# A change to a kernel

A Trainium2 kernel in raw Bass. Each change is traced through the code before it is run; then its result is given, and at the end why.

## The inputs

From the reference program:

~~~python
kernel_name = 'mk_xattn_ffn_d1_seqx_r4_9fed02'
~~~

The reference program's inputs, by name, type and shape:

~~~text
x: float32 [2, 1024, 256]
ctx_1024: float32 [2, 77, 256]
L0_xattn_Wq: float32 [256, 512]
L0_xattn_Wk: float32 [256, 512]
L0_xattn_Wv: float32 [256, 512]
L0_xattn_Wo: float32 [512, 256]
L0_xattn_bo: float32 [256]
L0_ffn_Wg: float32 [16, 256]
L0_ffn_We_gate: float32 [16, 128, 256]
L0_ffn_We_up: float32 [16, 128, 256]
L0_ffn_We_down: float32 [16, 256, 128]
L0_ffn_Ws_gate: float32 [512, 256]
L0_ffn_Ws_up: float32 [512, 256]
L0_ffn_Ws_down: float32 [256, 512]
L0_ffn_Wsg: float32 [1, 256]
~~~

## The kernel

This version passes the check below. Parts that the changes do not touch are left out, as marked.

~~~python
from contextlib import ExitStack
import concourse.bass as bass
from concourse import mybir
ALU = mybir.AluOpType
ACT = mybir.ActivationFunctionType
AX = mybir.AxisListType.X
F32 = mybir.dt.float32
BF16 = mybir.dt.bfloat16
I32 = mybir.dt.int32
# ... lines 10 to 16 stand in the diff
MASKED = -3.0e38
def build(nc, x, ctx_t, wk, wv, wq_t, wo, bo, w_router, w_expert, w_shared_in, w_shared_out, out):
    B, N, D = x.shape
    KD = D // P
    INNER = wk.shape[1]
    PAIRS = INNER // P
    M = ctx_t.shape[1] // B
    H = 2 * PAIRS
    HM = H * M
    HALF = HM // 2
    HH = H // 2
    KEYS = [min(P, HM - c) for c in range(0, HM, P)]
    KC = len(KEYS)
    SCALE = float(INNER // H) ** -0.5
    TB = N // P
    T = B * TB
    E = w_expert.shape[0]
    EW = w_expert.shape[2]
    NR = w_router.shape[1]
    SJ = w_shared_out.shape[0] // P
    SHID = SJ * P
    G4 = 4
# ... lines 39 to 46 stand in the diff
        def psum(name, shape):
            return ctx.enter_context(nc.psum_tensor(name, shape, F32))
# ... lines 49 to 60 stand in the diff
        we_sb = sb("we_sb", [P, E, EW])
# ... lines 62 to 68 stand in the diff
        rstd1 = sb("rstd1", [P, T])
        newton1 = sb("newton1", [P, T])
# ... lines 71 to 78 left out
        xn2 = sb("xn2", [P, 2, D])
# ... lines 80 to 94 left out
        picked = sb("picked", [P, T, E], BF16)
        picked_t = sb("picked_t", [P, E], BF16)
# ... lines 97 to 102 stand in the diff
        counts = sb("counts", [P, E])
        ntiles = sb("ntiles", [P, E])
        base = sb("base", [P, E])
        base_end = sb("base_end", [P, E])
        base_row = sb("base_row", [P, E])
        past = sb("past", [1, ET, E])
        ewf = sb("ewf", [1, ET])
        expert_off = sb("expert_off", [1, ET], I32)
        posf = sb("posf", [P, 2, T])
        pos = sb("pos", [P, 2, T], U32)
# ... lines 113 to 117 left out
        quad = psum("quad", [P, 2, 2, BANK])
        turned = psum("turned", [P, 2, BANK])
        result = psum("result", [P, 2, BANK])
        turned_flat = turned[:, :, :].rearrange("p a n -> p (a n)")
        result_x = result[:, 0, 0:D]
        vt_sb = scratch[:, :].rearrange("p (j b c) -> p j b c", j=PAIRS, b=B)
        second = scratch[:, 0:T * D].rearrange("p (t d) -> p t d", t=T)
        g_sb = folded[:, 0:B * KD * HM].rearrange("p (b k n) -> p b k n", b=B, k=KD)
        vo_sb = folded[:, B * KD * HM:].rearrange("p (b c n) -> p b c n", b=B, c=KC)
        at = [0]
        def part(n, size):
# ... lines 129 to 161 stand in the diff
            return (turned if j < 2 else result)[:, j % 2, 0:B * M]
        def vo_ps(n):
# ... lines 164 to 181 stand in the diff
            sp.dma_start(ctx_sb[:, :, :], ctx_t.rearrange("(k p) m -> p k m", p=P)).then_inc(S["kv_w_in"], 16)
            sp.dma_start(wk_sb[:, :, :], wk.rearrange("(k p) n -> p k n", p=P)).then_inc(S["kv_w_in"], 16)
            sp.dma_start(wqt_sb[:, :, :], wq_t.rearrange("(j p) n -> p j n", p=P)).then_inc(S["wq_in"], 16)
            sp.dma_start(wv_sb[:, :, :], wv.rearrange("(k p) n -> p k n", p=P)).then_inc(S["wv_in"], 16)
            sp.dma_start(wo_sb[:, :, :], wo.rearrange("(j p) n -> p j n", p=P)).then_inc(S["wo_in"], 16)
# ... lines 187 to 221 stand in the diff
                b, tb = t // TB, t % TB
                sp.dma_start(out_rows[:, b, tb - 1:tb + 1, :], x_all[:, t - 1:t + 1, :]).then_inc(S["out_stored"], 16)
            sp.wait_ge(S["out_stored"], 16 * (T // 2))
        @block.gpsimd
        def _(pool):
            link = [0]
            def linked(ins):
                link[0] += 1
                ins.then_inc(S["pool_link"], 1)
# ... lines 231 to 244 stand in the diff
                for s in range(NEWTON):
                    pool.tensor_tensor(w, y, y, ALU.mult)
                    if s == 0:
                        pool.tensor_scalar(hv, v, -0.5, None, ALU.mult)
                    pool.drain()
                    pool.tensor_scalar(w, w, hv, 1.5, ALU.mult, ALU.add)
                    pool.drain()
                    last = pool.tensor_tensor(y, y, w, ALU.mult)
                    if s < NEWTON - 1:
                        pool.drain()
                last.then_inc(S["rstd2_set"], 1)
            def normalize(t, par):
                pool.wait_ge(S["recip_set"], t + 1)
# ... lines 258 to 274 stand in the diff
            for t in range(LOOP1, T + 1):
                step(t, t % 2, True)
            linked(pool.iota(rank_first[:, :], pattern=[[-1, E]], base=E, channel_multiplier=0,
                             allow_small_or_imprecise_dtypes=True))
            pool.iota(step_rows[:, :], pattern=[[P, T]], base=0, channel_multiplier=0,
                      allow_small_or_imprecise_dtypes=True).then_inc(S["consts_set"], 1)
            pool.iota(tile_no[:, :], pattern=[[1, ET]], base=0, channel_multiplier=0,
                      allow_small_or_imprecise_dtypes=True).then_inc(S["consts_set"], 1)
            linked(pool.memset(before[:, :, :], 1.0))
            linked(pool.memset(earlier[:, :], 1.0))
            pool.memset(ones[:, :], 1.0).then_inc(S["consts_set"], 1)
            pool.affine_select(out=before[:, :, :], in_=before[:, :, :], compare_op=ALU.is_gt, fill=0.0, base=0,
                               pattern=[[1, E], [-1, E]], channel_multiplier=0).then_inc(S["consts_set"], 1)
            pool.affine_select(out=earlier[:, :], in_=earlier[:, :], compare_op=ALU.is_gt, fill=0.0, base=0,
# ... lines 289 to 307 stand in the diff
            def kv_t(w, ps_of, ready):
                for j in range(PAIRS):
                    for k in range(KD):
                        last = mm(ps_of(j), w[:, k, j * P:(j + 1) * P], ctx_sb[:, k, :],
                                  start=(k == 0), stop=(k == KD - 1))
                    last.then_inc(ready, 1)
            def fold_q(n):
# ... lines 315 to 320 left out
                for j in range(PAIRS):
                    c = (j % 2) * 2 * M
                    last = mm(g_ps(n)[:, j // 2, c:c + 2 * M], wqt_sb[:, j, k * P:(k + 1) * P],
                              kt_sb[:, j, b, :, :].rearrange("p a m -> p (a m)"), start=True, stop=True)
                last.then_inc(S["g_in_ps"], 1)
            def fold_o(b):
                for c in range(KC):
                    n = b * KC + c
                    if n >= 2:
# ... lines 330 to 337 stand in the diff
                if not static or t >= 3:
                    pe.wait_ge(S["pt_set_dve"], t - 2)
                if static and 1 <= t < 3:
                    pe.wait_ge(S["xt_set"], t)
                for k in range(KD):
                    last = transpose(turned[:, 1, (k + 1) * P:(k + 2) * P], xn1[:, par, k * P:(k + 1) * P], ident[:, :])
                last.then_inc(S["xt_in_ps"], 1)
            def scores(t, par, static=False):
                pe.wait_ge(S["xt_set"], t + 1)
                if not static or t >= 2:
                    pe.wait_ge(S["shifted"], t - 1)
                for half in range(2):
                    for k in range(KD):
                        last = mm(quad[:, par, half, 0:HALF], xt[:, par, k, :],
                                  g_sb[:, t // TB, k, half * HALF:(half + 1) * HALF],
                                  start=(k == 0), stop=(k == KD - 1))
                last.then_inc(S["scores_in_ps"], 1)
            def turn_probs(t, par, static=False):
# ... lines 356 to 360 left out
                for c in range(KC):
                    last = transpose(turned_flat[0:KEYS[c], c * P:(c + 1) * P], probs[:, par, c * P:c * P + KEYS[c]], ident[:, :])
                last.then_inc(S["pt_in_ps"], 1)
            def attend(t, par, static=False):
# ... lines 365 to 368 left out
                for c in range(KC):
                    last = mm(result_x, pt_sb[0:KEYS[c], c, :], vo_sb[0:KEYS[c], t // TB, c, :],
                              start=(c == 0), stop=(c == KC - 1))
                last.then_inc(S["attn_in_ps"], 1)
            def turn_xn2(t, par, static=False):
                pe.wait_ge(S["xn2_set"], t + 1)
                if not static or t >= 1:
                    pe.wait_ge(S["xn2t_set"], t)
                for k in range(KD):
                    last = transpose(result[:, 1, k * P:(k + 1) * P], xn2[:, par, k * P:(k + 1) * P], ident[:, :])
                last.then_inc(S["xn2t_in_ps"], 1)
            pe.wait_ge(S["kv_w_in"], 32)
            kv_t(wk_sb, lambda j: quad[:, j // 2, j % 2, 0:B * M], S["kt_in_ps"])
            pe.wait_ge(S["wv_in"], 16)
            kv_t(wv_sb, vt_ps, S["vt_in_ps"])
            pe.wait_ge(S["wq_in"], 16)
# ... lines 385 to 390 left out
            turn_x(1, 1, True)
            pe.wait_ge(S["g_set_dve"], KD)
# ... lines 393 to 398 stand in the diff
            fold_q(3)
            pe.wait_ge(S["g_set_dve"], B * KD)
# ... lines 401 to 405 left out
            def step(t, par, static=False):
                turn_probs(t, par, static)
                if not static or t + 2 < T:
                    scores(t + 2, par, static)
# ... lines 410 to 422 stand in the diff
                pe.wait_ge(S["xn2t_set"], G4 * (g + 1))
                if g == 0:
                    pe.wait_ge(S["shifted"], T)
                if g >= 2:
                    pe.wait_ge(S["lt_set"], g - 1)
                for k in range(KD):
                    last = mm(quad[0:NR, 0, g % 2, :], wr_sb[:, k, :], x2t_all[:, k, g * GT:(g + 1) * GT],
                              start=(k == 0), stop=(k == KD - 1))
                last.then_inc(S["lt_in_ps"], 1)
            for g in range(T // G4):
                pe.wait_ge(S["lt_set"], g + 1)
                for t in range(G4 * g, G4 * (g + 1)):
                    last = transpose(turned[:, 0, t * SCORE_W:t * SCORE_W + NR], lt_sb[:, t * P:(t + 1) * P], ident[0:NR, 0:NR])
            last.then_inc(S["logits_in_ps"], 1)
            def shared_in(g):
                for j in range(SJ):
                    n = g * SJ + j
                    if n >= 2:
                        pe.wait_ge(S["hs_set"], n - 1)
                    for half, ready in ((0, S["gate_in_ps"]), (1, S["up_in_ps"])):
                        for k in range(KD):
                            c = half * SHID + j * P
                            last = mm(quad[:, j % 2, half, :], wsi_sb[:, k, c:c + P], x2t_all[:, k, g * GT:(g + 1) * GT],
                                      start=(k == 0), stop=(k == KD - 1))
                        last.then_inc(ready, 1)
            def shared_out(g):
                pe.wait_ge(S["hs_set"], (g + 1) * SJ)
                for t in range(G4):
                    n = g * G4 + t
                    if n >= 2:
                        pe.wait_ge(S["shared_added"], n - 1)
                    for j in range(SJ):
                        last = mm(result[:, t % 2, 0:D], hs[:, g % 2, j, t * P:(t + 1) * P], wso_sb[:, j, :],
                                  start=(j == 0), stop=(j == SJ - 1))
                    last.then_inc(S["down_in_ps"], 1)
            pe.wait_ge(S["ws_in"], 32)
# ... lines 459 to 462 left out
            mm(ranks, earlier[:, :], picked[:, :, :].rearrange("p t e -> p (t e)"), start=True, stop=False)
            for t in range(T - 1):
                later = T - 1 - t
                last = mm(turned[:, 1, (t + 1) * E:T * E].rearrange("p (t e) -> p t e", e=E), ones[:, :],
                          picked[:, t, :].unsqueeze(1).to_broadcast([P, later, E]), start=False, stop=(t == T - 2))
            last.then_inc(S["ranks_in_ps"], 1)
            pe.wait_ge(S["picked_t_set"], 1)
# ... lines 470 to 526 stand in the diff
            copy = nc.scalar.copy
            x_rows = rows(x)
# ... lines 529 to 535 stand in the diff
                for a in range(2):
                    q = slice(a * P // 2, (a + 1) * P // 2)
                    at = (2 * j + a) * M
                    copy(vt_sb[q, j, :, at:at + M],
                         vt_ps(j)[q, :].rearrange("p (b m) -> p b m", b=B)).then_inc(S["vt_set"], 1)
            def g_out(n):
                act.wait_ge(S["g_in_ps"], n + 1)
                copy(g_sb[:, n // KD, n % KD, HALF:HM], g_ps(n)[:, 1, 0:HALF]).then_inc(S["g_set_act"], 1)
            def xt_out(t, par, static=False):
                act.wait_ge(S["xt_in_ps"], t + 1)
                if not static or t >= 2:
                    act.wait_ge(S["scores_in_ps"], t - 1)
                copy(xt[:, par, :, :].rearrange("p k c -> p (k c)"), turned[:, 1, P:P + D]).then_inc(S["xt_set"], 1)
            def vo_out(n):
                act.wait_ge(S["vo_in_ps"], n + 1)
                b, c = n // KC, n % KC
                copy(vo_sb[0:KEYS[c], b, c, :], vo_ps(n)[0:KEYS[c], :]).then_inc(S["vo_set"], 1)
# ... lines 553 to 567 left out
            def pt_out(t):
                act.wait_ge(S["pt_in_ps"], t + 1)
                copy(pt_sb[:, 0:KC - 1, :].rearrange("p c k -> p (c k)"), turned[:, 0, :]).then_inc(S["pt_set_act"], 1)
            def xn2t_out(t):
                act.wait_ge(S["xn2t_in_ps"], t + 1)
                copy(x2t_all[:, :, bass.ds(t * P, P)],
                     result[:, 1, 0:KD * P].rearrange("p (k c) -> p k c", k=KD)).then_inc(S["xn2t_set"], 1)
            def step(t, par, static=False):
                pt_out(t)
                if not static or t + 1 < T:
# ... lines 578 to 590 stand in the diff
                copy(lt_sb[:, g * GT:(g + 1) * GT], quad[0:NR, 0, g % 2, :]).then_inc(S["lt_set"], 1)
            def shared_tanh(n):
# ... lines 593 to 595 left out
                nc.scalar.activation(th[:, n % 2, :], quad[:, n % 2, 0, :], ACT.Tanh, scale=0.5).then_inc(S["tanh_set"], 1)
            shared_tanh(0)
# ... lines 598 to 604 stand in the diff
                if not static or t >= 2:
                    act.wait_ge(S["gu_in_ps"], t - 1)
                copy(xst[:, par, :, :].rearrange("p k c -> p (k c)"), turned[:, par, 0:D]).then_inc(S["xst_set"], 1)
            def expert_tanh(t, par, static=False):
                act.wait_ge(S["gu_in_ps"], t + 1)
                if not static or t >= 2:
# ... lines 611 to 640 stand in the diff
            v = nc.vector
            link = [0]
            def linked(ins):
                link[0] += 1
                ins.then_inc(S["dve_link"], 1)
                dve.wait_ge(S["dve_link"], link[0])
            dve.wait_ge(S["blocks_cleared"], 1)
            for j in range(PAIRS):
                dve.wait_ge(S["kt_in_ps"], j + 1)
                for a in range(2):
                    q = slice(a * P // 2, (a + 1) * P // 2)
                    v.tensor_copy(kt_sb[q, j, :, a, :],
                                  quad[q, j // 2, j % 2, 0:B * M].rearrange("p (b m) -> p b m", b=B)).then_inc(S["kt_set"], 1)
# ... lines 654 to 683 left out
                v.tensor_reduce(mx, s4, AX, ALU.max).then_inc(S["max_found"], 1)
# ... lines 685 to 689 left out
            def sums(t, par, static=False):
                dve.wait_ge(S["exps_set"], t + 1)
                v.tensor_reduce(ssum[:, par, :], probs[:, par, :].rearrange("p (h m) -> p h m", h=H), AX,
                                ALU.add).then_inc(S["summed"], 1)
                dve.wait_ge(S["summed"], t + 1)
                v.reciprocal(srec[:, par, :], ssum[:, par, :]).then_inc(S["recip_set"], 1)
# ... lines 696 to 705 left out
            norm1(G4, T)
            def pt_out(t):
                dve.wait_ge(S["pt_in_ps"], t + 1)
# ... lines 709 to 715 stand in the diff
                v.bn_stats(stats2[:, :], x_all[:, t, :]).then_inc(S["stats2_set"], 1)
                apart(dve)
                dve.wait_ge(S["stats2_set"], t + 1)
                v.bn_aggr(moments2[:, par, :], stats2[:, :]).then_inc(S["moments2_set"], 1)
                va, y, w = (z[:, par:par + 1] for z in (var2, rstd2, newton2))
                dve.wait_ge(S["moments2_set"], t + 1)
                v.tensor_scalar(va, moments2[:, par, 1:2], LN_EPS, None, ALU.add).then_inc(S["var2_set"], 1)
                dve.wait_ge(S["var2_set"], 2 * t + 1)
                v.tensor_scalar(w.bitcast(I32), va.bitcast(I32), 1, None, ALU.logical_shift_right).then_inc(S["var2_set"], 1)
                dve.wait_ge(S["var2_set"], 2 * t + 2)
                v.tensor_scalar(y.bitcast(I32), w.bitcast(I32), -1.0, float(RSQRT_MAGIC), ALU.mult,
                                ALU.add).then_inc(S["guess2_set"], 1)
            def apply2(t, par, static=False):
                dve.wait_ge(S["rstd2_set"], t + 1)
                if not static or t >= 2:
                    dve.wait_ge(S["xn2t_in_ps"], t - 1)
                    dve.wait_ge(xn2_saved[par], 8 * (t - par))
                v.tensor_scalar(xn2[:, par, :], x_all[:, t, :], moments2[:, par, 0:1], rstd2[:, par:par + 1],
                                ALU.subtract, ALU.mult).then_inc(S["xn2_set"], 1)
            def step(t, par, static=False):
                if not static or t + 1 < T:
                    shift(t + 1, 1 - par, static)
                if not static or t < T:
# ... lines 739 to 754 stand in the diff
            first_rank = rank_first[:, :].unsqueeze(1).to_broadcast([P, T, E])
            dve.wait_ge(S["logits_in_ps"], 1)
            linked(v.tensor_copy(lg[:, :, :], turned[:, 0, 0:T * SCORE_W].rearrange("p (t n) -> p t n", n=SCORE_W)[:, :, 0:NR]))
            dve.wait_ge(S["consts_set"], 5)
            def choose(l, top, oh):
                linked(v.tensor_reduce(top, l, AX, ALU.max))
                linked(v.tensor_tensor(eq[:, :, :], l, te(top), ALU.is_equal))
                linked(v.tensor_tensor(eq[:, :, :], eq[:, :, :], first_rank, ALU.mult))
# ... lines 763 to 768 left out
            v.tensor_tensor(picked[:, :, :], oh1[:, :, :], oh2[:, :, :], ALU.add).then_inc(S["picked_set"], 1)
# ... lines 770 to 772 left out
            def shared_h(n):
                g, j = n // SJ, n % SJ
                dve.wait_ge(S["tanh_set"], n + 1)
                v.scalar_tensor_tensor(ga[:, n % 2, :], th[:, n % 2, :], 1.0, quad[:, j % 2, 0, :], ALU.add,
                                       ALU.mult).then_inc(S["ga_set"], 1)
                dve.wait_ge(S["ga_set"], n + 1)
                dve.wait_ge(S["up_in_ps"], n + 1)
                if g >= 2:
                    dve.wait_ge(S["down_in_ps"], (g - 1) * G4)
                v.tensor_tensor(hs[:, g % 2, j, :], ga[:, n % 2, :], quad[:, j % 2, 1, :], ALU.mult).then_inc(S["hs_set"], 1)
# ... lines 783 to 797 left out
            v.tensor_copy(pos[:, :, :], posf[:, :, :]).then_inc(S["pos_set"], 1)
            linked(v.tensor_tensor(base_end[:, :], base[:, :], ntiles[:, :], ALU.add))
            linked(v.tensor_tensor(past[:, :, :], base_end[0:1, :].unsqueeze(1).to_broadcast([1, ET, E]),
                                   tile_no[:, :].unsqueeze(2).to_broadcast([1, ET, E]), ALU.is_le))
            linked(v.tensor_reduce(ewf[:, :], past[:, :, :], AX, ALU.add))
            linked(v.tensor_scalar(ewf[:, :], ewf[:, :], float(E - 1), float(EW), ALU.min, ALU.mult))
            v.tensor_copy(expert_off[:, :], ewf[:, :]).then_inc(S["experts_set"], 1)
            dve.wait_ge(S["egap_set"], 1)
            linked(v.tensor_scalar(gap[:, :], egap[:, :], 2.0, 2.0, ALU.mult, ALU.add))
            linked(v.reciprocal(w12[:, 0, :], gap[:, :]))
# ... lines 808 to 820 stand in the diff
                v.scalar_tensor_tensor(ega[:, par, :], eth[:, par, :], 1.0, quad[:, 0, par, 0:P], ALU.add,
# ... lines 822 to 825 left out
                v.tensor_tensor(eh[:, par, :], ega[:, par, :], quad[:, 0, par, P:2 * P], ALU.mult).then_inc(S["eh_set"], 1)
            def eht_out(t, par, static=False):
                dve.wait_ge(S["eht_in_ps"], t + 1)
                if not static or t >= 2:
                    dve.wait_ge(S["y_in_ps"], t - 1)
# ... lines 831 to 862 stand in the diff
    import numpy as np
# ... lines 864 to 867 left out
    B, N, D = x.shape
    M = c.shape[1]
    gate, up, down = a["L0_ffn_We_gate"], a["L0_ffn_We_up"], a["L0_ffn_We_down"]
    E, HID, _ = gate.shape
    KD = D // P
# ... lines 873 to 897 left out
~~~

## The check

Each version is built for the chip and then run in the instruction-level simulator with its race detector on. The run must end, and the outputs must be finite and agree with the reference within bounds. A version can fail by a data race, a semaphore race, a deadlock, NaN or inf, wrong values, a read of memory that it has not written, or a refusal by the build. The simulator fills memory that was never written with NaN and refuses most reads of bytes that still belong to an earlier tile.

## Change 1, to the kernel above

~~~diff
--- before.py
+++ after.py
@@ -10,7 +10,8 @@
 U32 = mybir.dt.uint32
 P = 128
 BANK = 512
-RING = 4
+XS_RING = 8
+YS_RING = 4
 LN_EPS = 1e-5
 RSQRT_MAGIC = 0x5F3759DF
 NEWTON = 3
@@ -39,8 +40,9 @@
     GT = G4 * P
     ET = 2 * T + E - 1
     SCORE_W = NR + 1
-    xs_dram = nc.dram_tensor("tokens_by_expert", (ET * P, D), F32, kind="Internal").ap()
-    ys_dram = nc.dram_tensor("results_by_expert", (ET * P, D), F32, kind="Internal").ap()
+    XW = D + 4
+    xs_dram = nc.dram_tensor("tokens_by_expert", (ET * P, XW), F32, kind="Internal").ap()
+    results_dram = nc.dram_tensor("results", (2 * T * P + P, D), F32, kind="Internal").ap()
     with ExitStack() as ctx:
         def sb(name, shape, dt=F32):
             return ctx.enter_context(nc.sbuf_tensor(name, shape, dt))
@@ -49,12 +51,13 @@
         def sem(name):
             return ctx.enter_context(nc.semaphore(name))
         x_all = sb("x_all", [P, T, D])
-        xn2_all = sb("xn2_all", [P, T, D])
+        xn2_all = sb("xn2_all", [P, T, XW])
         x2t_all = sb("x2t_all", [P, KD, T * P])
         scratch = sb("scratch", [P, PAIRS * B * KC * P])
         ctx_sb = sb("ctx_sb", [P, KD, B * M])
         attn_w = sb("attn_w", [P, 4, KD * INNER])
-        bo_sb = sb("bo_sb", [P, D])
+        bo_sb = sb("bo_sb", [1, D])
+        head0 = sb("head0", [1, P])
         kt_sb = sb("kt_sb", [P, PAIRS, B, 2, M])
         folded = sb("folded", [P, B * KD * HM + B * KC * D])
         wr_sb = sb("wr_sb", [P, KD, NR])
@@ -62,7 +65,7 @@
         wsi_sb = sb("wsi_sb", [P, KD, 2 * SHID])
         wso_sb = sb("wso_sb", [P, SJ, D])
         ident = sb("ident", [P, P])
-        zeros = sb("zeros", [P, D])
+        filler = sb("filler", [P, XW])
         stats = sb("stats", [P, T, 6])
         moments1 = sb("moments1", [P, T, 2])
         var1 = sb("var1", [P, T])
@@ -97,6 +100,8 @@
         earlier = sb("earlier", [P, P], BF16)
         ones = sb("ones", [P, P], BF16)
         rank_first = sb("rank_first", [P, E])
+        result_row = sb("result_row", [P, T], I32)
+        send_row = sb("send_row", [P, XS_RING], I32)
         step_rows = sb("step_rows", [P, T])
         before = sb("before", [P, E, E])
         tile_no = sb("tile_no", [1, ET])
@@ -129,33 +134,33 @@
             view = folded[:, at[0]:at[0] + n * size].rearrange("p (n c) -> p n c", n=n)
             at[0] += n * size
             return view
-        xs, ys = part(RING, D), part(RING, D)
+        xs, ys = part(XS_RING, XW), part(YS_RING, D)
         xst = part(2, KD * P).rearrange("p n (k c) -> p n k c", k=KD)
         eth, ega, eh, eht = part(2, P), part(2, P), part(2, P), part(2, P)
-        first = xn2_all
+        first = xn2_all[:, :, 0:D]
         lt_sb = scratch[0:NR, 0:T * P]
         wk_sb = attn_w[:, 0, :].rearrange("p (k n) -> p k n", k=KD)
         wv_sb = attn_w[:, 1, :].rearrange("p (k n) -> p k n", k=KD)
         wqt_sb = attn_w[:, 2, :].rearrange("p (j n) -> p j n", j=PAIRS)
         wo_sb = attn_w[:, 3, :].rearrange("p (j n) -> p j n", j=PAIRS)
         hs = attn_w[:, :, :].rearrange("p a (b n) -> p (a b) n", n=GT).rearrange("p (g j) n -> p g j n", g=2)
-        names = """kv_w_in wv_in wq_in wo_in bo_in wr_in ws_in we_in zero_filled zeros_set blocks_cleared
+        names = """kv_w_in wv_in wq_in wo_in bo_in wr_in ws_in we_in rows_filled filler_set blocks_cleared
             ident_cleared ident_set kt_in_ps kt_set vt_in_ps vt_set g_in_ps g_set_dve g_set_act vo_in_ps vo_set
             dve_link pool_link consts_set
-            xn1_set x_biased xt_in_ps xt_set scores_in_ps max_found shifted exps_set summed recip_set probs_set
+            xn1_set xt_in_ps xt_set scores_in_ps max_found shifted exps_set summed recip_set probs_set
             pt_in_ps pt_set_act pt_set_dve attn_in_ps x2_set stats2_set moments2_set var2_set guess2_set
             rstd2_set xn2_set xn2t_in_ps xn2t_set
             lt_in_ps lt_set logits_in_ps picked_set picked_t_set ranks_in_ps counts_in_ps gaps_set egap_set tgate_set
-            pos_set experts_set weights_set scattered
+            pos_set experts_set weights_set scattered first_sent rows_set head0_set
             gate_in_ps up_in_ps tanh_set ga_set hs_set down_in_ps shared_added
             xst_in_ps xst_set gu_in_ps eth_set ega_set eh_set eht_in_ps eht_set y_in_ps ys_set
             first_added combined out_stored""".split()
         S = {n: sem(n) for n in names}
         x_in = [sem(f"x_in{c}") for c in range(T // G4)]
         xn2_saved = [sem(f"xn2_saved{c}") for c in range(2)]
-        xs_in = [sem(f"xs_in{c}") for c in range(RING)]
-        ys_stored = [sem(f"ys_stored{c}") for c in range(RING)]
-        gathered = [sem(f"gathered{t}") for t in range(T)]
+        xs_in = [sem(f"xs_in{c}") for c in range(XS_RING)]
+        ys_sent = [sem(f"ys_sent{c}") for c in range(YS_RING)]
+        results_in = [sem(f"results_in{q}") for q in range(T // G4)]
         def g_ps(n):
             return quad[:, n, :, :] if n < KD else result[:, :, :]
         def vt_ps(j):
@@ -164,18 +169,22 @@
             return (turned if n % 2 else result)[:, 0, 0:D]
         def rows(ap):
             return ap.rearrange("b (p t) d -> p b t d", p=P)
-        LOOP0, LOOP1 = 2, T - 4
+        LOOP0, LOOP1 = 4, T - 4
         def tile_loop(eng, body):
             with eng.Fori(0, (LOOP1 - LOOP0) // 2) as i:
                 for c in range(2):
                     body(i * 2 + (LOOP0 + c), c)
-        ELOOP = (ET - 3) // RING * RING
-        def expert_loop(eng, body):
-            with eng.Fori(0, ELOOP // RING) as i:
-                for c in range(RING):
-                    body(i * RING + c, c, i)
+        ELOOP = (ET - 3) // XS_RING * XS_RING
+        def expert_steps(eng, step):
+            for t in range(XS_RING):
+                step(t, t, 0, t // YS_RING, True)
+            with eng.Fori(1, ELOOP // XS_RING) as i:
+                for c in range(XS_RING):
+                    step(i * XS_RING + c, c, i, i * (XS_RING // YS_RING) + c // YS_RING, False)
+            for t in range(ELOOP, ET):
+                step(t, t % XS_RING, t // XS_RING, t // YS_RING, True)
         def apart(eng):
-            eng.wait_ge(S["zeros_set"], 1)
+            eng.wait_ge(S["filler_set"], 1)
         block = ctx.enter_context(nc.Block())
         @block.sync
         def _(sp):
@@ -187,35 +196,39 @@
             sp.dma_start(wr_sb[:, :, :], w_router.rearrange("(k p) n -> p k n", p=P)).then_inc(S["wr_in"], 16)
             sp.dma_start(wsi_sb[:, :, :], w_shared_in.rearrange("(k p) n -> p k n", p=P)).then_inc(S["ws_in"], 16)
             sp.dma_start(wso_sb[:, :, :], w_shared_out.rearrange("(j p) n -> p j n", p=P)).then_inc(S["ws_in"], 16)
-            sp.wait_ge(S["zeros_set"], 1)
+            sp.wait_ge(S["filler_set"], 2)
             sp.dma_start(xs_dram.rearrange("(r p) d -> p r d", p=P),
-                         zeros[:, :].unsqueeze(1).to_broadcast([P, ET, D])).then_inc(S["zero_filled"], 16)
+                         filler[:, :].unsqueeze(1).to_broadcast([P, ET, XW])).then_inc(S["rows_filled"], 16)
             sp.dma_start(we_sb[:, :, :], w_expert.rearrange("e p n -> p e n")).then_inc(S["we_in"], 16)
             def save(t, par):
                 sp.wait_ge(S["xn2_set"], t + 1)
-                sp.dma_start(xn2_all[:, t, :], xn2[:, par, :]).then_inc(xn2_saved[par], 16)
+                sp.dma_start(xn2_all[:, t, 0:D], xn2[:, par, :]).then_inc(xn2_saved[par], 16)
             for t in range(LOOP0):
                 save(t, t % 2)
             tile_loop(sp, save)
             for t in range(LOOP1, T):
                 save(t, t % 2)
             sp.wait_ge(S["scattered"], 16 * 2 * T)
-            for t in range(RING):
+            for t in range(XS_RING):
                 sp.dma_start(xs[:, t, :], xs_dram[t * P:(t + 1) * P, :]).then_inc(xs_in[t], 16)
-            def load(t, slot):
-                sp.wait_ge(S["xst_in_ps"], t + 1)
-                sp.dma_start(xs[:, slot, :], xs_dram[bass.ds((t + RING) * P, P), :]).then_inc(xs_in[slot], 16)
-            def store(t, slot):
-                sp.wait_ge(S["ys_set"], t + 1)
-                sp.dma_start(ys_dram[bass.ds(t * P, P), :], ys[:, slot, :]).then_inc(ys_stored[slot], 16)
-            with sp.Fori(0, ELOOP // RING - 1) as i:
-                for c in range(RING):
-                    load(i * RING + c, c)
-                    store(i * RING + c, c)
-            for t in range(ELOOP - RING, ET):
-                if t + RING < ET:
-                    load(t, t % RING)
-                store(t, t % RING)
+            def load(t, c, i, r, static):
+                if not static or t + XS_RING < ET:
+                    sp.wait_ge(ys_sent[c % YS_RING], (r + 1) * 16)
+                    sp.dma_start(xs[:, c, :], xs_dram[bass.ds((t + XS_RING) * P, P), :]).then_inc(xs_in[c], 16)
+            for t in range(XS_RING):
+                load(t, t, 0, t // YS_RING, True)
+            with sp.Fori(1, ELOOP // XS_RING - 1) as i:
+                for c in range(XS_RING):
+                    load(i * XS_RING + c, c, i, i * (XS_RING // YS_RING) + c // YS_RING, False)
+            for t in range(ELOOP - XS_RING, ET):
+                load(t, t % XS_RING, t // XS_RING, t // YS_RING, True)
+            for slot in range(YS_RING):
+                sp.wait_ge(ys_sent[slot], 16 * len(range(slot, ET, YS_RING)))
+            for q in range(T // G4):
+                for c, buf in enumerate((first, second)):
+                    sp.dma_start(buf[:, q * G4:(q + 1) * G4, :],
+                                 results_dram[c * T * P:(c + 1) * T * P, :].rearrange("(p t) d -> p t d", p=P)[
+                                     :, q * G4:(q + 1) * G4, :]).then_inc(results_in[q], 16)
             out_rows = rows(out)
             for t in range(1, T, 2):
                 sp.wait_ge(S["combined"], t + 1)
@@ -231,14 +244,17 @@
                 pool.wait_ge(S["pool_link"], link[0])
             pool.memset(kt_sb[:, :, :, :, :], 0.0).then_inc(S["blocks_cleared"], 1)
             pool.memset(ident[:, :], 0.0).then_inc(S["ident_cleared"], 1)
-            pool.memset(zeros[:, :], 0.0).then_inc(S["zeros_set"], 1)
+            pool.memset(filler[:, :], 0.0).then_inc(S["filler_set"], 1)
             pool.wait_ge(S["ident_cleared"], 1)
             pool.affine_select(out=ident[:, :], in_=ident[:, :], compare_op=ALU.not_equal, fill=1.0, base=0,
                                pattern=[[-1, P]], channel_multiplier=1).then_inc(S["ident_set"], 1)
             pool.memset(scratch[:, :], 0.0).then_inc(S["blocks_cleared"], 1)
-            def bias(t):
-                pool.wait_ge(S["xn1_set"], t + 1)
-                pool.tensor_tensor(x_all[:, t, :], x_all[:, t, :], bo_sb[:, :], ALU.add).then_inc(S["x_biased"], 1)
+            linked(pool.memset(head0[:, :], 0.0))
+            pool.memset(head0[:, 0:M], 1.0).then_inc(S["head0_set"], 1)
+            pool.wait_ge(S["filler_set"], 1)
+            pool.iota(filler[:, D:D + 1].bitcast(I32), pattern=[[0, 1]], base=2 * T * P,
+                      channel_multiplier=1).then_inc(S["filler_set"], 1)
+            pool.iota(result_row[:, :], pattern=[[1, T]], base=0, channel_multiplier=T).then_inc(S["rows_set"], 1)
             def newton(t, par):
                 v, hv, y, w = (z[:, par:par + 1] for z in (var2, half2, rstd2, newton2))
                 pool.wait_ge(S["guess2_set"], t + 1)
@@ -258,17 +274,12 @@
                 p3 = probs[:, par, :].rearrange("p (h m) -> p h m", h=H)
                 pool.tensor_tensor(p3, p3, srec[:, par, :].unsqueeze(2).to_broadcast([P, H, M]),
                                    ALU.mult).then_inc(S["probs_set"], 1)
-            pool.wait_ge(S["bo_in"], 16)
-            for t in range(3):
-                bias(t)
             normalize(0, 0)
             def step(t, par, static=False):
-                if not static or t + 3 < T:
-                    bias(t + 3)
-                if not static or t >= 1:
-                    newton(t - 1, 1 - par)
                 if not static or t + 1 < T:
                     normalize(t + 1, 1 - par)
+                if not static or 1 <= t <= T:
+                    newton(t - 1, 1 - par)
             for t in range(LOOP0):
                 step(t, t % 2, True)
             tile_loop(pool, step)
@@ -289,19 +300,26 @@
                                pattern=[[1, P]], channel_multiplier=-1).then_inc(S["consts_set"], 1)
             for c in range(2):
                 pool.wait_ge(xn2_saved[c], 16 * (T // 2))
-            pool.wait_ge(S["zero_filled"], 16)
+            pool.wait_ge(S["rows_filled"], 16)
             pool.wait_ge(S["pos_set"], 1)
-            for t in range(T):
-                for c in range(2):
+            for c in range(2):
+                if c == 1:
+                    pool.wait_ge(S["scattered"], 16 * T)
+                pool.tensor_scalar(xn2_all[:, :, D].bitcast(I32), result_row[:, :], float(c * T * P), None,
+                                   ALU.add).then_inc(S["rows_set"], 1)
+                pool.wait_ge(S["rows_set"], c + 2)
+                for t in range(T):
                     pool.indirect_dma_start(xs_dram, bass.IndirectOffsetOnAxis(pos[:, c, t:t + 1], 0),
                                             xn2_all[:, t, :], None).then_inc(S["scattered"], 16)
-            pool.wait_ge(S["scattered"], 16 * 2 * T)
-            for slot in range(RING):
-                pool.wait_ge(ys_stored[slot], 16 * len(range(slot, ET, RING)))
-            for t in range(T):
-                for c, rows_of in enumerate((first, second)):
-                    pool.indirect_dma_start(rows_of[:, t, :], None, ys_dram,
-                                            bass.IndirectOffsetOnAxis(pos[:, c, t:t + 1], 0)).then_inc(gathered[t], 16)
+            def send(t, c, i, r, static):
+                row = send_row[:, c:c + 1]
+                number = xs[:, c, D:D + 1].bitcast(I32)
+                pool.wait_ge(S["ys_set"], t + 1)
+                pool.tensor_tensor(row, number, filler[:, 0:1].bitcast(I32), ALU.add)
+                pool.drain()
+                pool.indirect_dma_start(results_dram, bass.IndirectOffsetOnAxis(row.bitcast(U32), 0),
+                                        ys[:, c % YS_RING, :], None).then_inc(ys_sent[c % YS_RING], 16)
+            expert_steps(pool, send)
         @block.tensor
         def _(pe):
             mm, transpose = nc.tensor.matmul, nc.tensor.transpose
@@ -330,8 +348,10 @@
                         pe.wait_ge(S["vo_set"], n - 1)
                     pairs = [j for j in range(PAIRS) if j * 2 * M < c * P + KEYS[c] and (j + 1) * 2 * M > c * P]
                     for j in pairs:
-                        last = mm(vo_ps(n)[0:KEYS[c], :], vt_sb[:, j, b, c * P:c * P + KEYS[c]],
-                                  wo_sb[:, j, :], start=(j == pairs[0]), stop=(j == pairs[-1]))
+                        last = mm(vo_ps(n)[0:KEYS[c], :], vt_sb[:, j, b, c * P:c * P + KEYS[c]], wo_sb[:, j, :],
+                                  start=(j == pairs[0]), stop=(j == pairs[-1] and c > 0))
+                    if c == 0:
+                        last = mm(vo_ps(n)[0:KEYS[c], :], head0[:, :], bo_sb[:, :], start=False, stop=True)
                     last.then_inc(S["vo_in_ps"], 1)
             def turn_x(t, par, static=False):
                 pe.wait_ge(S["xn1_set"], t + 1)
@@ -393,6 +413,8 @@
             pe.wait_ge(S["g_set_act"], KD)
             scores(0, 0, True)
             pe.wait_ge(S["wo_in"], 16)
+            pe.wait_ge(S["bo_in"], 16)
+            pe.wait_ge(S["head0_set"], 1)
             fold_o(0)
             fold_q(2)
             turn_x(2, 0, True)
@@ -410,13 +432,14 @@
                 if not static or t + 3 < T:
                     turn_x(t + 3, 1 - par, static)
                 attend(t, par, static)
-                if not static or t >= 1:
-                    turn_xn2(t - 1, 1 - par, static)
+                if not static or t >= 2:
+                    turn_xn2(t - 2, par, static)
             for t in range(LOOP0):
                 step(t, t % 2, True)
             tile_loop(pe, step)
             for t in range(LOOP1, T):
                 step(t, t % 2, True)
+            turn_xn2(T - 2, 0, True)
             turn_xn2(T - 1, 1, True)
             pe.wait_ge(S["wr_in"], 16)
             for g in range(T // G4):
@@ -470,57 +493,54 @@
             mm(result[:, 1, 0:E], ones[:, :], picked_t[:, :], start=True, stop=True).then_inc(S["counts_in_ps"], 1)
             shared_in(1)
             shared_out(0)
+            shared_in(2)
             shared_out(1)
+            shared_out(2)
+            experts = we_sb[:, :, :].rearrange("p e n -> p (e n)")
+            def weights_at(t):
+                return pe.value_load(expert_off[0:1, bass.ds(t, 1)], min_val=0, max_val=(E - 1) * EW)
             def turn_xs(t, slot, par, load_no):
-                pe.wait_ge(xs_in[slot], 16 * load_no)
+                pe.wait_ge(xs_in[slot], load_no * 16)
                 for k in range(KD):
                     last = transpose(turned[:, par, k * P:(k + 1) * P], xs[:, slot, k * P:(k + 1) * P], ident[:, :])
                 last.then_inc(S["xst_in_ps"], 1)
-            def expert_in(t, par):
-                off = pe.value_load(expert_off[0:1, bass.ds(t, 1)], min_val=0, max_val=(E - 1) * EW)
+            def expert_in(t, par, off):
                 pe.wait_ge(S["xst_set"], t + 1)
-                we = we_sb[:, :, :].rearrange("p e n -> p (e n)")
                 for k in range(KD):
-                    last = mm(quad[:, 0, par, 0:2 * P], xst[:, par, k, :], we[:, bass.ds(off + k * 2 * P, 2 * P)],
+                    last = mm(quad[:, 0, par, 0:2 * P], xst[:, par, k, :], experts[:, bass.ds(off + k * 2 * P, 2 * P)],
                               start=(k == 0), stop=(k == KD - 1))
                 last.then_inc(S["gu_in_ps"], 1)
             def turn_h(t, par):
                 pe.wait_ge(S["eh_set"], t + 1)
                 transpose(quad[:, 1, par, 0:P], eh[:, par, :], ident[:, :]).then_inc(S["eht_in_ps"], 1)
-            def expert_out(t, par, static=False):
-                off = pe.value_load(expert_off[0:1, bass.ds(t, 1)], min_val=0, max_val=(E - 1) * EW)
+            def expert_out(t, par, off, static=False):
+                pe.wait_ge(S["eht_set"], t + 1)
                 if not static or t >= 2:
                     pe.wait_ge(S["ys_set"], t - 1)
-                pe.wait_ge(S["eht_set"], t + 1)
-                we = we_sb[:, :, :].rearrange("p e n -> p (e n)")
-                mm(result[:, par, 0:D], eht[:, par, :], we[:, bass.ds(off + KD * 2 * P, D)],
+                mm(result[:, par, 0:D], eht[:, par, :], experts[:, bass.ds(off + KD * 2 * P, D)],
                    start=True, stop=True).then_inc(S["y_in_ps"], 1)
             pe.wait_ge(S["experts_set"], 1)
             pe.wait_ge(S["we_in"], 16)
+            off0, off1 = weights_at(0), weights_at(1)
             turn_xs(0, 0, 0, 1)
             turn_xs(1, 1, 1, 1)
-            expert_in(0, 0)
+            expert_in(0, 0, off0)
             turn_xs(2, 2, 0, 1)
-            expert_in(1, 1)
-            pe.wait_ge(S["shared_added"], 2 * G4)
-            def expert_step(t, c, i, static=False):
+            expert_in(1, 1, off1)
+            pe.wait_ge(S["shared_added"], 3 * G4)
+            def expert_step(t, c, i, r, static):
+                more = not static or t + 2 < ET
+                off_in = weights_at(t + 2) if more else None
+                off_out = weights_at(t)
                 turn_h(t, c % 2)
                 if not static or t + 3 < ET:
-                    turn_xs(t + 3, (c + 3) % RING, (c + 1) % 2, i + (c + 3) // RING + 1)
-                if not static or t + 2 < ET:
-                    expert_in(t + 2, c % 2)
-                expert_out(t, c % 2, static)
-            for t in range(RING):
-                expert_step(t, t, 0, True)
-            with pe.Fori(1, ELOOP // RING) as i:
-                for c in range(RING):
-                    expert_step(i * RING + c, c, i)
-            for t in range(ELOOP, ET):
-                expert_step(t, t % RING, t // RING, True)
+                    turn_xs(t + 3, (c + 3) % XS_RING, (c + 1) % 2, i + ((c + 3) // XS_RING + 1))
+                if more:
+                    expert_in(t + 2, c % 2, off_in)
+                expert_out(t, c % 2, off_out, static)
+            expert_steps(pe, expert_step)
             pe.wait_ge(S["ys_set"], ET)
-            shared_in(2)
             shared_in(3)
-            shared_out(2)
             shared_out(3)
         @block.scalar
         def _(act):
@@ -529,7 +549,7 @@
             for c in range(T // G4):
                 b, tb = c * G4 // TB, c * G4 % TB
                 act.dma_start(x_all[:, c * G4:(c + 1) * G4, :], x_rows[:, b, tb:tb + G4, :]).then_inc(x_in[c], 16)
-            act.dma_start(bo_sb[:, :], bo.unsqueeze(0).to_broadcast([P, D])).then_inc(S["bo_in"], 16)
+            act.dma_start(bo_sb[:, :], bo.unsqueeze(0)).then_inc(S["bo_in"], 16)
             act.wait_ge(S["blocks_cleared"], 2)
             for j in range(PAIRS):
                 act.wait_ge(S["vt_in_ps"], j + 1)
@@ -578,13 +598,14 @@
                     exps(t + 1, 1 - par)
                 if not static or t + 3 < T:
                     xt_out(t + 3, 1 - par, static)
-                if not static or t >= 1:
-                    xn2t_out(t - 1)
+                if not static or t >= 2:
+                    xn2t_out(t - 2)
             for t in range(LOOP0):
                 step(t, t % 2, True)
             tile_loop(act, step)
             for t in range(LOOP1, T):
                 step(t, t % 2, True)
+            xn2t_out(T - 2)
             xn2t_out(T - 1)
             for g in range(T // G4):
                 act.wait_ge(S["lt_in_ps"], g + 1)
@@ -598,7 +619,7 @@
             act.wait_ge(S["gaps_set"], 1)
             nc.scalar.activation(tgate[:, :], lg[:, :, E], ACT.Tanh, scale=0.5).then_inc(S["tgate_set"], 1)
             nc.scalar.activation(egap[:, :], gap[:, :], ACT.Exp).then_inc(S["egap_set"], 1)
-            for n in range(1, 2 * SJ):
+            for n in range(1, 3 * SJ):
                 shared_tanh(n)
             def xst_out(t, par, static=False):
                 act.wait_ge(S["xst_in_ps"], t + 1)
@@ -611,30 +632,24 @@
                     act.wait_ge(S["ega_set"], t - 1)
                 nc.scalar.activation(eth[:, par, :], quad[:, 0, par, 0:P], ACT.Tanh,
                                      scale=0.5).then_inc(S["eth_set"], 1)
-            def y_out(t, c, i, static=False):
+            def y_out(t, c, r, static):
                 act.wait_ge(S["y_in_ps"], t + 1)
-                if not static or t >= RING:
-                    act.wait_ge(ys_stored[c], 16 * i)
-                copy(ys[:, c, :], result[:, c % 2, 0:D]).then_inc(S["ys_set"], 1)
+                if not static or t >= YS_RING:
+                    act.wait_ge(ys_sent[c % YS_RING], r * 16)
+                copy(ys[:, c % YS_RING, :], result[:, c % 2, 0:D]).then_inc(S["ys_set"], 1)
             xst_out(0, 0, True)
             xst_out(1, 1, True)
             expert_tanh(0, 0, True)
             xst_out(2, 0, True)
             expert_tanh(1, 1, True)
-            def expert_step(t, c, i, static=False):
+            def expert_step(t, c, i, r, static):
                 if not static or t + 3 < ET:
                     xst_out(t + 3, (c + 1) % 2)
                 if not static or t + 2 < ET:
                     expert_tanh(t + 2, c % 2)
-                y_out(t, c, i, static)
-            for t in range(RING):
-                expert_step(t, t, 0, True)
-            with act.Fori(1, ELOOP // RING) as i:
-                for c in range(RING):
-                    expert_step(i * RING + c, c, i)
-            for t in range(ELOOP, ET):
-                expert_step(t, t % RING, t // RING, True)
-            for n in range(2 * SJ, 4 * SJ):
+                y_out(t, c, r, static)
+            expert_steps(act, expert_step)
+            for n in range(3 * SJ, 4 * SJ):
                 shared_tanh(n)
         @block.vector
         def _(dve):
@@ -709,7 +724,6 @@
                 v.tensor_copy(pt_sb[0:KEYS[-1], KC - 1, :], turned[0:KEYS[-1], 1, 0:P]).then_inc(S["pt_set_dve"], 1)
             def residual(t, par):
                 dve.wait_ge(S["attn_in_ps"], t + 1)
-                dve.wait_ge(S["x_biased"], t + 1)
                 v.tensor_tensor(x_all[:, t, :], result_x, x_all[:, t, :], ALU.add).then_inc(S["x2_set"], 1)
                 apart(dve)
                 dve.wait_ge(S["x2_set"], t + 1)
@@ -739,16 +753,16 @@
                     pt_out(t)
                 if not static or t + 3 < T:
                     apply1(t + 3, 1 - par, static)
-                if not static or t >= 1:
-                    residual(t - 1, 1 - par)
                 if not static or t + 1 < T:
                     sums(t + 1, 1 - par, static)
-                if not static or t >= 1:
-                    apply2(t - 1, 1 - par, static)
+                if not static or 1 <= t <= T:
+                    residual(t - 1, 1 - par)
+                if not static or t >= 2:
+                    apply2(t - 2, par, static)
             for t in range(LOOP0):
                 step(t, t % 2, True)
             tile_loop(dve, step)
-            for t in range(LOOP1, T + 1):
+            for t in range(LOOP1, T + 2):
                 step(t, t % 2, True)
             def te(z):
                 return z.unsqueeze(2).to_broadcast([P, T, E])
@@ -808,13 +822,17 @@
             linked(v.tensor_tensor(w12[:, 1, :], w12[:, 0, :], egap[:, :], ALU.mult))
             dve.wait_ge(S["tgate_set"], 1)
             linked(v.tensor_scalar(sgate[:, :], tgate[:, :], 0.25, 0.25, ALU.mult, ALU.add))
-            for n in range(2, 2 * SJ):
-                shared_h(n)
             def add_shared(t):
                 dve.wait_ge(S["down_in_ps"], t + 1)
                 v.scalar_tensor_tensor(x_all[:, t, :], result[:, t % 2, 0:D], sgate[:, t:t + 1],
                                        x_all[:, t, :], ALU.mult, ALU.add).then_inc(S["shared_added"], 1)
-            for t in range(2 * G4):
+            for n in range(2, 2 * SJ):
+                shared_h(n)
+            for t in range(G4):
+                add_shared(t)
+            for n in range(2 * SJ, 3 * SJ):
+                shared_h(n)
+            for t in range(G4, 3 * G4):
                 add_shared(t)
             def expert_h(t, par, static=False):
                 dve.wait_ge(S["eth_set"], t + 1)
@@ -831,32 +849,26 @@
                 v.tensor_copy(eht[:, par, :], quad[:, 1, par, 0:P]).then_inc(S["eht_set"], 1)
             expert_h(0, 0, True)
             expert_h(1, 1, True)
-            def expert_step(t, c, i, static=False):
+            def expert_step(t, c, i, r, static):
                 eht_out(t, c % 2, static)
                 if not static or t + 2 < ET:
                     expert_h(t + 2, c % 2)
-            for t in range(RING):
-                expert_step(t, t, 0, True)
-            with dve.Fori(1, ELOOP // RING) as i:
-                for c in range(RING):
-                    expert_step(i * RING + c, c, i)
-            for t in range(ELOOP, ET):
-                expert_step(t, t % RING, t // RING, True)
+            expert_steps(dve, expert_step)
             def combine(t):
-                dve.wait_ge(gathered[t], 32)
+                dve.wait_ge(results_in[t // G4], 32)
                 dve.wait_ge(S["shared_added"], t + 1)
                 v.scalar_tensor_tensor(x_all[:, t, :], first[:, t, :], w12[:, 0, t:t + 1], x_all[:, t, :],
                                        ALU.mult, ALU.add).then_inc(S["first_added"], 1)
                 dve.wait_ge(S["first_added"], t + 1)
                 v.scalar_tensor_tensor(x_all[:, t, :], second[:, t, :], w12[:, 1, t:t + 1], x_all[:, t, :],
                                        ALU.mult, ALU.add).then_inc(S["combined"], 1)
-            for n in range(2 * SJ, 3 * SJ):
-                shared_h(n)
             for n in range(3 * SJ, 4 * SJ):
                 shared_h(n)
-            for t in range(2 * G4):
+                if n > 3 * SJ:
+                    combine(n - 3 * SJ - 1)
+            for t in range(SJ - 1, 3 * G4):
                 combine(t)
-            for t in range(2 * G4, T):
+            for t in range(3 * G4, T):
                 add_shared(t)
                 combine(t)
 def kernel(**inputs):
~~~

### Trace

1. The diff, in order.
- Constants: `RING` becomes `XS_RING = 8` and `YS_RING = 4`.
- DRAM: `xs_dram` rows widen to `XW = D + 4`. `ys_dram` is replaced by `results_dram` with `2*T*P + P` rows.
- SBUF: `xn2_all` becomes `[P, T, XW]`, `bo_sb` becomes `[1, D]`, and `zeros` becomes `filler [P, XW]`. `head0`, `result_row` and `send_row` are new.
- Views of `folded`, and `first`; semaphore names; `LOOP0` from 2 to 4; `expert_steps`.
- SP: fill, save, xs loads gated by `ys_sent`, plain result loads.
- Pool: bias removed, index iotas, scatter by choice `c`, a `send` per expert tile.
- PE: bias folded into `fold_o`, `turn_xn2` two tiles late, `shared_in(2)`/`shared_out(2)` moved earlier, offsets loaded earlier.
- ACT and DVE: matching reorderings.

2. Shapes. `quad[:, n, :, :] if n < KD` on a dimension of 2, with `fold_q(3)` present, suggests KD=2, D=256, B=2. `shared_in(3)` gives T=16. `pt_sb[:, 0:KC-1]` copied from one 512-wide bank gives KC=5. The `hs` view gives PAIRS=4 if SJ=4. With HM at least 520, `folded` holds at least 4*520 + 10*256 = 4640 words. The parts need 8*260 + 4*256 + 512 + 4*256 = 4640. They fit.

3. Does the bias fold give the same sum? For c=0 the pair loop ends with stop False, then `mm(..., head0[:, :], bo_sb[:, :], start=False, stop=True)` adds bo to key rows 0..M-1, those of head 0. That head's normalized probabilities sum to 1, so each row gains bo once. `head0` is zeroed through `linked`, then set to one with `head0_set`, which PE awaits along with `bo_in`. This closes.

4. Does delaying `turn_xn2` form a cycle? At step t, DVE runs sums(t+1), residual(t-1), apply2(t-2). Pool runs normalize(t+1), then newton(t-1). apply2(t-2) needs newton(t-2), from Pool step t-1. residual(t-1) needs attend(t-1), from PE step t-1. PE's turn_xn2(t-2) comes after attend(t). No backward edge appears. At the end DVE runs to T+1=17, giving apply2(15); PE adds tiles 14 and 15. In `moments2`, residual(t-1) writes slot 1-par while apply2(t-2) reads slot par. This closes.

5. Shared expert order. hs for g=2 needs `down_in_ps` >= 4, met by `shared_out(0)`, which PE issues before `shared_in(2)`. DVE does h 2..7, add 0..3, h 8..11, add 4..11. PE's n=4 waits for `shared_added` 3 and n=11 for 10. Experts write `quad` only after `shared_out(2)` waited for hs_set 12, and write `result` after shared_added 12. At the end, h 13..15 interleave combine 0..2, then 3..11, then add and combine 12..15. Every count is met.

6. Expert rings. Tile t is send number t//4+1 on its ys slot, so load(t) waiting for `(r + 1) * 16` waits for send t itself, and the load of t+8 overwrites xs only after that. `y_out` waits for r*16, the earlier sends of its slot, so one DMA per `ys_sent` semaphore is in flight. For t=8, r=2 means 32, sends 0 and 4. `load_no` for t=5 is 0+1+0=1 in slot 0, yet slot 0 belongs to tile 8: with c=5, (5+3)//8+1 = 2, not 1. That is the second load, correct. `send_row` slot c is rewritten only after send t+4 has completed on the same ys slot. This closes.

7. Are the indices right? `result_row` is p*T+t, and choice c adds c*T*P, at most 4095, exact in fp32. The SP view `"(p t) d -> p t d"` matches. The second choice's index write waits for `scattered` 16*T. `rows_set` reaches 2, then 3, as awaited. `send` adds int32 zero from `filler`; the Trainium skill's GPSIMD page states that a 32-bit integer add with all operands of one type is exact. A drain precedes the DMA.

8. Do sends overlap in DRAM? Padding rows carry 2*T*P+p, the same for every tile. Sends t and t+1 sit in different ys slots, and a drain precedes each DMA. With ET = 2T+E-1, tiles with padding at the same partition can be adjacent. The DMA page of the Trainium skill says two DMAs are not ordered by queue. Nothing reads those rows, and whether neighbours share one depends on routing.

9. Who writes each column of `xn2_all`? `save` writes `xn2_all[:, t, 0:D]`, columns 0..255. Pool writes `xn2_all[:, :, D].bitcast(I32)`, column 256. Columns 257..259 did not exist before the change, and no hunk writes them: no memset covers `xn2_all`, unlike `filler`, which is zeroed over all XW. The scatter source is `xn2_all[:, t, :]`, all 260 columns, for each of 32 DMAs. So 12 bytes per row are read before any write. If that read passed, they would travel to `xs_dram` and on into `xs[:, t, :]` as the NaN fill.

10. Does the NaN reach a result? `turn_xs` reads columns 0..255, `send` reads column D, and ys is D wide. The values are moved but never computed with. The output stays finite; the offence is the read itself.

11. Weighing. The scatter's read of columns D+1..D+3 happens on every schedule and before any send. The dump-row writes come later. Arithmetic, rings and waits otherwise close. The forecast is a refused read of unwritten memory at the first scatter, with doubt about whether a plain copy of unused columns counts.

Verdict before the run: it reads memory that it has not written, or goes out of bounds (chance of passing: 42 in 100).

### Result

The version read memory that it had not written, or went out of bounds.

~~~text
RuntimeError: Attempt to read data for sbuf tensor xn2_all (id: 7) accessed memory that's partially uninitialized
~~~

## Trying a fix

Step 9 found this fault: the message names `xn2_all`, whose columns `D + 1` to `D + 3` no line writes, while the scatter reads all `XW` columns. Setting them once on Pool, waited for through `linked`, keeps the widened row and its contiguous copy.

~~~diff
--- before.py
+++ after.py
@@ -250,4 +250,5 @@
                                pattern=[[-1, P]], channel_multiplier=1).then_inc(S["ident_set"], 1)
             pool.memset(scratch[:, :], 0.0).then_inc(S["blocks_cleared"], 1)
+            linked(pool.memset(xn2_all[:, :, D + 1:XW], 0.0))
             linked(pool.memset(head0[:, :], 0.0))
             pool.memset(head0[:, 0:M], 1.0).then_inc(S["head0_set"], 1)
~~~

The memset supplies the three missing columns; `save` and the index write supply the others. Pool waits for it before any scatter, and no awaited count besides `pool_link`, kept by `linked`, moves. No space is added. Chance of passing: 66 in 100.

The patched version passed the check.

The run confirms the forecast of a pass; nothing ran on a chip. The patch gives the three columns a writer, and keeps the whole change. No result depends on those columns, so the patch alters no output and only quiets the check. Setting `XW = D + 1` would remove the spare columns instead, untested.

## Why change 1 failed

The rule is the check's: a DMA's read of unwritten SBUF memory fails, even where the bytes are only copied. Before the change `xn2_all` was D wide and `save` wrote all of each row, so the whole-row scatter had a writer for every byte.

Only the checker objects. `turn_xs` reads columns below D and `send` reads column D, so the code shows that stale bytes in the last three columns would reach no result on a chip (not run).

The trace in hindsight. The forecast before the change was run was right, for the right cause, which step 9 decided.

Step 6 holds one false clause, mended later in the same step: "load_no for t=5 is 0+1+0=1 in slot 0". With c=5, (5+3)//8+1 is 2.

Step 2 infers the sizes from slices; the fault needs only `XW = D + 4`.

The result settles step 11's doubt: a copy of unused columns counts as a read. Step 8's dump-row writes also stand in the patched version, which was not refused for them; a drain precedes each send's DMA, and the code shows nothing reading those rows.

To carry over. When a buffer's rows are widened to carry extra fields and whole rows are then copied by DMA, list the writer of every column, padding included, before the first copy.
